# A change to a kernel

A Trainium2 kernel in raw Bass. Each change is traced through the code before it is run; then its result is given, and at the end why.

## The inputs

From the reference program:

~~~python
kernel_name = 'mk_decoder_postln_d1_seqx_r4_19af16'
~~~

The reference program's inputs, by name, type and shape:

~~~text
x: float32 [32, 128, 256]
ctx_2048: float32 [32, 128, 512]
mask_BxS2_fk1: float32 [32, 128]
L0_attn_Wq: float32 [256, 256]
L0_attn_Wk: float32 [256, 256]
L0_attn_Wv: float32 [256, 256]
L0_attn_conv_q: float32 [256, 4]
L0_attn_conv_k: float32 [256, 4]
L0_attn_conv_v: float32 [256, 4]
L0_attn_Wb: float32 [256, 4]
L0_attn_fir_s: float32 [256, 3]
L0_attn_fir_m: float32 [256, 15]
L0_attn_fir_l: float32 [256, 64]
L0_attn_gW1: float32 [5376, 512]
L0_attn_gb1: float32 [512]
L0_attn_gW2: float32 [512, 20]
L0_attn_gb2: float32 [20]
L0_attn_log_tau: float32 [4]
L0_attn_eps_logit: float32 [4, 5]
L0_attn_norm_w: float32 [64]
L0_attn_Wo: float32 [256, 256]
L0_xattn_W_src: float32 [512, 512]
L0_xattn_b_src: float32 [512]
L0_xattn_W_tgt: float32 [256, 256]
L0_xattn_b_tgt: float32 [256]
L0_xattn_W_out: float32 [256, 512]
L0_xattn_b_out: float32 [256]
L0_ffn_w_router: float32 [8, 256]
L0_ffn_wg: float32 [8, 256, 352]
L0_ffn_wu: float32 [8, 256, 352]
L0_ffn_wd: float32 [8, 352, 256]
L0_ffn_wg_s: float32 [256, 352]
L0_ffn_wu_s: float32 [256, 352]
L0_ffn_wd_s: float32 [352, 256]
~~~

## The kernel

This version passes the check below. Parts that the changes do not touch are left out, as marked.

~~~python
import math
import concourse.bass as bass
from concourse import mybir
from contextlib import ExitStack, contextmanager
B, L, D = 32, 128, 256
H, DV = 4, 64
NP = 5
TAPS = 4
FIRS = (3, 15, 64)
CTX = 512
XH, XD = 8, 32
GH = 512
NE, EH = 8, 352
KD = D // 128
BLK = 512
BB = BLK // L
NBLK = B * L // BLK
CB = 32
NC = L // CB
FC = 16
TC = FC // 2
HALF = L // 2
NFC = D // FC
SLOT_TILES = 2 * B + NE
HT = -(-EH // 128)
HR = [min(128, EH - 128 * t) for t in range(HT)]
# ... lines 27 to 31 left out
HK = DV // FC
# ... lines 33 to 36 left out
def pair_loop(eng, count, step):
    step(0, 0)
    step(0, 1)
    with eng.Fori(1, count // 2) as j:
        step(j, 0)
        step(j, 1)
def skewed_pair_loop(eng, count, early, late):
    early(0, 0)
    early(0, 1)
    late(0, 0)
    early(1, 0)
    late(0, 1)
    with eng.Fori(1, count // 2 - 1) as j:
        early(j, 1)
        late(j, 0)
        early(j + 1, 0)
        late(j, 1)
    last = count // 2 - 1
    early(last, 1)
    late(last, 0)
    late(last, 1)
def wide(ap, shape, axis):
    return ap.unsqueeze(axis).broadcast_to(shape)
def staged_pair_loop(eng, count, *stages):
# ... lines 61 to 63 left out
        for step, lag in stages:
# ... lines 65 to 74 left out
def unrolled(count, *stages):
    for n in range(count + max(lag for _, lag in stages)):
        for step, lag in stages:
            if 0 <= n - lag < count:
                step(n - lag)
# ... lines 80 to 94 left out
def value_tile(M, n):
    return M.value[:, :, bass.ds(n, 1), :].rearrange("p k b c -> p k (b c)")
def value_heads(M, n):
    return M.value[:, :, bass.ds(n, 1), :].rearrange("p (h k) b c -> p h k (b c)", k=HK)
def filtered_tile(M, n):
    return M.filtered[:, :, :, bass.ds(n, 1), :].rearrange("p f k b c -> p (f k) (b c)")
def filtered_heads(M, n):
    return M.filtered[:, :, :, bass.ds(n, 1), :].rearrange("p f (h k) b c -> p (f h) k (b c)", k=HK)
def chunks(ap):
    return ap.rearrange("p (k c) -> p k c", c=FC)
def over_chunks(ap, n):
    return wide(wide(ap, [128, n, HK], 2), [128, n, HK, FC], 3)
def build_constants(nc, M):
    with signals(nc) as signal, ExitStack() as ctx:
# ... lines 109 to 130 left out
        def _(pool):
            pool.memset(M.ident[:, :], 0.0).then_inc(zeroed, 1)
# ... lines 133 to 137 left out
            pool.affine_select(out=M.ident[:, :], in_=M.ident[:, :], compare_op=ALU.not_equal, fill=1.0,
# ... lines 139 to 142 left out
        def _(act):
# ... lines 144 to 146 left out
            act.activation(softp[:, 1, :], softp[:, 0, :], ACT.Exp, scale=-1.0).then_inc(act_step, 1)
            act.wait_ge(act_step, 2)
            act.activation(softp[:, 2, :], softp[:, 1, :], ACT.Ln, bias=1.0).then_inc(act_step, 1)
            act.activation(epsl[:, :, :], epsl[:, :, :], ACT.Exp, scale=-1.0).then_inc(act_step, 1)
        @block.vector
        def _(dve):
            steps = [0]
            def link(ins):
                steps[0] += 1
                ins.then_inc(dve_step, 1)
# ... lines 157 to 159 left out
                link(dve.tensor_scalar(M.wo[:, k, :], M.wo[:, k, :], norm_w[:, 0:1], None, ALU.mult))
            dve.wait_ge(act_step, 4)
            link(dve.tensor_scalar(logtau[:, :], logtau[:, :], 0.0, 0.5, ALU.max, ALU.add))
            link(dve.tensor_tensor(logtau[:, :], logtau[:, :], softp[:, 2, :], ALU.add))
            link(dve.reciprocal(M.inv_tau[:, :], logtau[:, :]))
            link(dve.tensor_scalar(epsl[:, :, :], epsl[:, :, :], 1.0, None, ALU.add))
            link(dve.reciprocal(epsl[:, :, :], epsl[:, :, :]))
            link(dve.tensor_scalar(M.floor[:, :, :], epsl[:, :, :], 0.2, None, ALU.mult))
            link(dve.tensor_reduce(M.keep[:, :], M.floor[:, :, :], AX.X, ALU.add))
            link(dve.tensor_scalar(M.keep[:, :], M.keep[:, :], -1.0, 1.0, ALU.mult, ALU.add))
# ... lines 170 to 176 stand in the diff
        def sem(name):
            return signal(name)
        wqkv = sb("wqkv", [128, 3, KD, D])
        taps = sb("conv_taps", [128, 3, KD, TAPS])
        wb = sb("wb", [128, KD, H])
        headsel = sb("headsel", [128, 2])
        xT = sb("xT_block", [128, 2, KD, BLK])
        conv = sb("conv_acc", [128, NT, BLK])
        qkv = sb("qkv_block", [128, 2, NT, BLK])
        squares = sb("qk_squares", [128, 2, 2 * KD, BLK])
        tanh_b = sb("tanh_beta", [128, 2, BB, H])
        ssq = sb("qk_ssq", [128, 2, BB, 2 * H])
        neg_decay = sb("neg_decay", [128, 2, BB, H])
# ... lines 190 to 256 stand in the diff
                        pe.matmul(psum[:, S_BANK, 12 * q + 2 * t:12 * q + 2 * t + 2], squares[:, u, t, tok],
                                  headsel[:, :], start=True, stop=True)
# ... lines 259 to 339 stand in the diff
            dve.wait_ge(taps_step, 1)
# ... lines 341 to 376 stand in the diff
                                  ALU.mult).then_inc(decay_step, 1)
                dve.wait_ge(decay_step, 3 * n + 2)
                dve.tensor_tensor(M.decay[:, here, :], M.beta_r[:, here, :], ssq[:, u, :, H:2 * H],
                                  ALU.mult).then_inc(decay_step, 1)
# ... lines 381 to 422 stand in the diff
                                   ALU.add).then_inc(gate_step, 1)
                done += 1
            pool.wait_ge(gate_step, done)
            pool.tensor_scalar(M.gw1s[:, :], gsum[:, 0, :], M.stat_scale[:, 0:1], None, ALU.mult)
def invert_and_filter(nc, M):
    NFIR = len(FIRS)
    with signals(nc) as signal, ExitStack() as ctx:
        def sb(name, shape):
            return ctx.enter_context(nc.sbuf_tensor(name, shape, fp32))
        def sem(name):
            return signal(name)
        nd = sb("neg_decay_blocks", [128, NC, CB, CB])
        inv = sb("inverses", [128, NC, CB, CB])
        prod = sb("products", [128, 2, 2, (CB - 1) * (CB - 1)])
        toep = sb("toep", [REACH, 2, NFIR, QUART, TC])
        window = sb("window", [REACH, 2, NQ, B, FC])
        psum = ctx.enter_context(nc.psum_tensor("fir_psum", [128, 2, FC, NQ * B], fp32))
        SHORT = HALF - 16
        PIECES = NFIR * NQ
        nd_in = sem("nd_in")
        inv_row = [sem(f"inv_row{g}") for g in range(2)]
        inv_mul = [sem(f"inv_mul{g}") for g in range(2)]
        inv_set = sem("inv_set")
        inv_stored = sem("inv_stored")
        blank = sem("window_blank")
        toep_in = [sem(f"toep_in{w}") for w in range(2)]
        window_in = [sem(f"window_in{u}") for u in range(2)]
        half_done = [sem(f"fir_half_done{w}") for w in range(2)]
        fir_kept = [sem(f"fir_kept{u}") for u in range(2)]
        block = ctx.enter_context(nc.Block())
        @block.sync
        def _(sp):
            sp.dma_start(nd[:, :, :, :], M.nd_dram.rearrange("b h (c i) j -> (b h) c i j", i=CB)).then_inc(nd_in, 16)
            sp.wait_ge(blank, 2)
            def load(j, u):
                n = 2 * j + u
                for w in range(2):
                    sp.wait_ge(half_done[w], n)
                    block_of = bass.ds(2 * n + w, 1)
# ... lines 462 to 465 left out
            def load_window(j, u):
                n = 2 * j + u
                chunk = bass.ds(n, 1)
                if not is_first(j):
                    sp.wait_ge(half_done[1], n - 1)
                for q in range(NQ):
                    first = max(0, QUART * q - HALF)
                    last = QUART * (q + 1)
                    sp.dma_start(window[REACH - (last - first):REACH, u, q, :, :].rearrange("p b c -> p (b c)"),
                                 M.value[first:last, chunk, :, :].rearrange("p k b c -> p (k b c)")).then_inc(window_in[u], 16)
# ... lines 476 to 479 left out
            with sp.Fori(1, NFC // 2) as j:
# ... lines 481 to 483 left out
            for g in range(2):
                sp.wait_ge(inv_row[g], CB - 1)
            sp.dma_start(M.inv_dram.rearrange("b h (c i) j -> (b h) c i j", i=CB), inv[:, :, :, :]).then_inc(inv_stored, 16)
# ... lines 487 to 492 left out
        def _(pe):
# ... lines 494 to 503 left out
            pair_loop(pe, NFC, filters)
        @block.scalar
        def _(act):
            def keep(j, u):
                n = 2 * j + u
                act.wait_ge(half_done[1], n + 1)
                for q in range(NQ):
                    for f in range(NFIR):
                        act.activation(M.filtered[q * QUART:(q + 1) * QUART, f, bass.ds(n, 1), :, :].rearrange("p k b c -> p (k b) c"),
                                       psum[f * QUART:(f + 1) * QUART, u, :, q * B:(q + 1) * B].rearrange("p c b -> p b c"),
                                       ACT.Copy).then_inc(fir_kept[u], 1)
            pair_loop(act, NFC, keep)
        @block.vector
        def _(dve):
            dve.memset(inv[:, :, :, :], 0.0).then_inc(inv_set, 1)
            dve.wait_ge(inv_set, 1)
            for c in range(NC):
                ins = dve.memset(inv[:, c, :, :].rearrange("p k i -> p (k i)")[:, 0:CB * CB:CB + 1], 1.0)
            ins.then_inc(inv_set, 1)
# ... lines 523 to 537 left out
def mix_paths(nc, M):
    P, W, PW = 2, DV * H, 2 * DV * H
    PAIRS = B // P
    with signals(nc) as signal, ExitStack() as ctx:
        def sb(name, shape):
            return ctx.enter_context(nc.sbuf_tensor(name, shape, fp32))
        qT = sb("qT_tiles", [128, KD, P * L])
        kT = sb("kT_tiles", [128, KD, P * L])
        xT = sb("xT_tiles", [128, KD, P * L])
# ... lines 547 to 572 left out
        psum = ctx.enter_context(nc.psum_tensor("mix_psum", [128, 8, 512], fp32))
# ... lines 574 to 580 left out
        gate_in = signal("gate_tiles_in")
# ... lines 582 to 630 left out
        def _(sp):
            sp.dma_start(gw1x[:, :, :], M.gw1_dram[0:D, :].rearrange("(k p) n -> p k n", p=128)).then_inc(gw1x_in, 16)
            sp.wait_ge(blank, 2)
            def load_keys(j, u):
                cols = bass.ds(P * L * (2 * j + u), P * L)
                sp.wait_ge(scores_mm, 2 * j + u)
                sp.dma_start(kT[:, :, :], M.kT_dram[:, cols].rearrange("(k p) n -> p k n", p=128)).then_inc(keys_in, 16)
                sp.dma_start(qT[:, :, :], M.qT_dram[:, cols].rearrange("(k p) n -> p k n", p=128)).then_inc(keys_in, 16)
            def inverse_rows(j, u, c):
                rows = slice(c * CB, c * CB + CB)
                return M.inv_dram[pairs(j, u), :, rows, :].rearrange("b h t c -> t (b h) c")
            def load_grams(j, u):
# ... lines 643 to 645 left out
                for c in range(NC):
                    rows = slice(c * CB, c * CB + CB)
                    sp.dma_start(inv[rows, :, :, rows].rearrange("t b h c -> t (b h) c"),
                                 inverse_rows(j, u, c)).then_inc(grams_in, 16)
            def load_solver(j, u):
                if not is_early(j, u, 2):
                    sp.wait_ge(rows_mm, NC * (2 * j + u - 1))
                for c in range(NC):
                    rows = slice(c * CB, c * CB + CB)
# ... lines 655 to 660 left out
            def load_x(j, u):
                cols = bass.ds(P * L * (2 * j + u), P * L)
                sp.wait_ge(residual_kept, 2 * j + u)
                sp.dma_start(x[:, :, :], M.x_dram[cols, :].rearrange("(b t) n -> t b n", t=L)).then_inc(x_in, 16)
            staged_pair_loop(sp, PAIRS, (load_solver, 1), (load_keys, 1), (load_gate, 1), (load_x, 3), (load_grams, 0))
        @block.tensor
        def _(pe):
            def scores(j, u):
# ... lines 669 to 671 left out
                for t in range(P):
                    for h in range(H):
                        rows = slice((h % 2) * DV, (h % 2) * DV + DV)
                        at = (2 * t + h // 2) * L
# ... lines 676 to 679 left out
            def cross_blocks(j, u):
# ... lines 681 to 685 left out
                for t in range(P):
                    for h in range(H):
                        at = h * (L - CB)
# ... lines 689 to 691 left out
            def solve_rows(c):
                rows = slice(c * CB, c * CB + CB)
                def step(j, u):
# ... lines 695 to 701 left out
                    for t in range(P):
                        for h in range(H):
                            at = t * W + h * DV
# ... lines 705 to 708 left out
            def delta_rows(j, u):
# ... lines 710 to 712 left out
                for t in range(P):
                    for h in range(H):
                        at = t * W + h * DV
# ... lines 716 to 724 left out
            def hidden_x(m):
                def step(j, u):
# ... lines 727 to 733 left out
                    at = (m % 2) * P * L
# ... lines 735 to 739 left out
            def hidden_stats(g):
                def step(j, u):
                    i = 2 * j + u
                    if g == 0:
                        pe.wait_ge(statT_kept, i + 1)
                    for m in (2 * g, 2 * g + 1):
                        at = (m % 2) * P * L
                        mm = pe.matmul(psum[:, GATE + g, at:at + P * L], M.gw1s[:, m * 128:m * 128 + 128], statT[:, :],
                                       start=False, stop=(m % 2 == 1))
                    mm.then_inc(hidden_mm, 1)
# ... lines 750 to 758 left out
            def mixedT(j, u):
# ... lines 760 to 762 left out
                for t in range(P):
                    for k in range(KD):
                        at = k * P * L + t * L
# ... lines 766 to 781 left out
        def _(act):
# ... lines 783 to 786 left out
            def keep_cross(j, u):
# ... lines 788 to 791 left out
                for c in range(1, NC):
                    rows = slice(0, c * CB)
# ... lines 794 to 797 left out
            def keep_rows(c):
                rows = slice(c * CB, c * CB + CB)
                def step(j, u):
                    i = 2 * j + u
                    act.wait_ge(rows_mm, NC * i + c + 1)
                    act.activation(xs[rows, u, :], psum[rows, SOLVE, :], ACT.Copy).then_inc(row_kept, 1)
# ... lines 804 to 821 left out
            def gelu(g):
                def step(j, u):
                    i = 2 * j + u
                    act.wait_ge(hidden_mm, 2 * i + g + 1)
                    act.wait_ge(logits_mm, i)
                    for m in (2 * g, 2 * g + 1):
                        at = (m % 2) * P * L
                        a = act.activation(hid[:, m, :], psum[:, GATE + g, at:at + P * L], ACT.Gelu, bias=M.gb1[:, m:m + 1])
                    a.then_inc(gelu_done, 1)
# ... lines 831 to 878 left out
                def step(j, u):
                    i = 2 * j + u
                    if not is_early(j, u, 2):
                        dve.wait_ge(statsT_mm, i - 1)
                    fir, val = filtered_heads(M, tile(j, u, t)), value_heads(M, tile(j, u, t))
                    for s, mag in ((0, False), (2, True)):
                        dve.tensor_reduce(stat[:, u, t, 0:12, s], fir, AX.XY, ALU.add, apply_absolute_value=mag)
                        dve.tensor_reduce(stat[:, u, t, 16:20, s], val, AX.XY, ALU.add, apply_absolute_value=mag)
# ... lines 887 to 1022 left out
def attend(nc, M):
# ... lines 1024 to 1027 left out
    with signals(nc) as signal, ExitStack() as ctx:
        def sb(name, shape):
            return ctx.enter_context(nc.sbuf_tensor(name, shape, fp32))
# ... lines 1031 to 1053 left out
        upd = sb("update", [128, P, D])
# ... lines 1055 to 1062 left out
        spsum = ctx.enter_context(nc.psum_tensor("score_psum", [128, 4, 512], fp32))
        psum = ctx.enter_context(nc.psum_tensor("attend_psum", [128, 4, 512], fp32))
        USES = ((("keys", 0), ("queries", 0), ("turn_x2", 4)),
                (("turn_x1", 0), ("output_x1", 0), ("values", 0), ("turn_update", 2)),
                (("probs10", 2), ("probs00", 2), ("average0", 2), ("router", 4)),
                (("output", 3), ("probs01", 2), ("probs11", 2), ("average1", 2)))
# ... lines 1069 to 1099 left out
        def bank(what, cols=slice(0, 512)):
# ... lines 1101 to 1221 left out
                def step(i):
                    pe.wait_ge(exp_done[t], i + 1)
                    wait_free(pe, what, i)
                    for h in range(4):
                        mm = pe.transpose(bank(what, slice(h * L, h * L + L)), sc[:, i % 2, t, 4 * half + h, :], M.ident[:, :])
                    mm.then_inc(filled[BANK[what]], 1)
# ... lines 1228 to 1230 left out
                def step(i):
                    wait_emptied(pe, f"probs{t}0", i)
                    wait_emptied(pe, f"probs{t}1", i)
                    wait_emptied(pe, "values", i)
                    wait_free(pe, what, i)
                    for h in range(XH):
                        at = 2 * (h % 4) + h // 4
                        mm = pe.matmul(bank(what, slice(h * (XD + 1), (h + 1) * (XD + 1))), scT[:, t, at, :],
                                       val[:, i % 2, t, h, :], start=True, stop=True)
                    mm.then_inc(filled[BANK[what]], 1)
# ... lines 1241 to 1301 left out
                def step(i):
                    act.wait_ge(shifted[t], i + 1)
                    act.activation(sc[:, i % 2, t, :, :], sc[:, i % 2, t, :, :], ACT.Exp).then_inc(exp_done[t], 1)
# ... lines 1305 to 1307 left out
                def step(i):
                    wait_filled(act, what, i)
                    wait_filled(act, f"average{t}", i - 1)
                    act.activation(scT[:, t, 4 * half:4 * half + 4, :].rearrange("p h t -> p (h t)"), bank(what), ACT.Copy
                                   ).then_inc(emptied[BANK[what]], 1)
# ... lines 1313 to 1342 left out
            def keep_values(i):
                wait_filled(dve, "values", i)
                wait_filled(dve, "average0", i - 2)
                wait_filled(dve, "average1", i - 2)
                dve.tensor_tensor(val[:, i % 2, :, :, 0:XD], bank("values").rearrange("p (b h d) -> p b h d", b=P, d=XD),
                                  wide(b_val[:, :].rearrange("p (h d) -> p h d", d=XD), [128, P, XH, XD], 1),
                                  ALU.add).then_inc(emptied[BANK["values"]], 1)
# ... lines 1350 to 1363 left out
                def step(i):
                    dve.wait_ge(scores_mm, i + 1)
                    dve.wait_ge(shut_made, i + 1)
                    wait_filled(dve, f"probs{t}0", i - 2)
                    wait_filled(dve, f"probs{t}1", i - 2)
                    raw = spsum[:, :, :].rearrange("p b (a k s) -> p (b a) k s", k=P, s=L)
                    dve.scalar_tensor_tensor(out=sc[:, i % 2, t, :, :], in0=raw[:, :, t, :], scalar=SCALE,
                                             in1=wide(shut[:, t * L:t * L + L], [128, XH, L], 1), op0=ALU.mult,
                                             op1=ALU.add).then_inc(scaled[t], 1)
                return step
            def max_scores(t):
                def step(i):
                    dve.wait_ge(scaled[t], i + 1)
                    dve.wait_ge(shifted[t], i)
                    dve.tensor_reduce(mx[:, t, :], sc[:, i % 2, t, :, :], AX.X, ALU.max).then_inc(max_done[t], 1)
# ... lines 1379 to 1381 left out
                def step(i):
                    wait_filled(dve, what, i)
                    av = bank(what, slice(0, XH * (XD + 1))).rearrange("p (h d) -> p h d", d=XD + 1)
                    dve.reciprocal(den[:, t, :], av[:, :, XD]).then_inc(den_done[t], 1)
                    dve.wait_ge(den_done[t], i + 1)
                    wait_filled(dve, "turn_update", i - 1)
                    dve.tensor_tensor(upd[:, t, :].rearrange("p (h d) -> p h d", d=XD), av[:, :, 0:XD],
                                      wide(den[:, t, :], [128, XH, XD], 2), ALU.mult).then_inc(emptied[BANK[what]], 1)
# ... lines 1390 to 1432 left out
                def step(i):
                    pool.wait_ge(max_done[t], i + 1)
                    pool.tensor_tensor(sc[:, i % 2, t, :, :], sc[:, i % 2, t, :, :], wide(mx[:, t, :], [128, XH, L], 2),
                                       ALU.subtract).then_inc(shifted[t], 1)
# ... lines 1437 to 1446 left out
    def __init__(self, nc, M, signal, ctx, name, first, psum=None):
        def sb(what, shape):
            return ctx.enter_context(nc.sbuf_tensor(f"{name}_{what}", shape, fp32))
        self.M, self.first = M, first
# ... lines 1451 to 1453 left out
        self.psum = ctx.enter_context(nc.psum_tensor(f"{name}_psum", [128, 6, BLK], fp32)) if psum is None else psum
        self.x2T_in = [signal(f"{name}_x2T_in{u}") for u in range(2)]
        self.chunk_mm = signal(f"{name}_chunk_mm")
        self.silu_done = signal(f"{name}_silu_done")
# ... lines 1458 to 1463 left out
        at = (self.first + i) * BLK
# ... lines 1465 to 1467 left out
        c, rows = HT * i + t, slice(0, HR[t])
# ... lines 1469 to 1472 left out
        for bank, w in ((self.GATE, self.M.wg), (self.UP, self.M.wu)):
# ... lines 1474 to 1477 left out
    def silu(self, act, i, t):
        c, rows = HT * i + t, slice(0, HR[t])
        act.wait_ge(self.chunk_mm, c + 1)
        if c >= 2:
            act.wait_ge(self.hid_done, c - 1)
        act.activation(self.gate[rows, c % 2, :], self.psum[rows, 2 * (c % 2) + self.GATE, :], ACT.Silu
                       ).then_inc(self.silu_done, 1)
    def hidden(self, dve, i, t):
        c, rows = HT * i + t, slice(0, HR[t])
# ... lines 1487 to 1507 left out
def route(nc, M):
    with signals(nc) as signal, ExitStack() as ctx:
        def sb(name, shape, dt=fp32):
            return ctx.enter_context(nc.sbuf_tensor(name, shape, dt))
        SET = 8
# ... lines 1513 to 1515 left out
        before = sb("before", [128, 128])
# ... lines 1517 to 1523 left out
        both = sb("hot_both", [128, B, NE])
# ... lines 1525 to 1772 left out
        def sb(name, shape):
            return ctx.enter_context(nc.sbuf_tensor(name, shape, fp32))
        def pair(name):
            return [signal(f"{name}{u}") for u in range(2)]
        rows = sb("unit_rows", [128, 2, D])
# ... lines 1778 to 1781 left out
        done = sb("unit_out", [128, 2, D])
        psum = ctx.enter_context(nc.psum_tensor("unit_psum", [128, 2, 4, 512], fp32))
# ... lines 1784 to 1859 left out
                def step(j, u):
                    chosen[what] = pe.value_load(M.expert_of[0:1, bass.ds(2 * j + u, 1)], min_val=0, max_val=NE - 1)
# ... lines 1862 to 1911 left out
            def silu(j, u):
                act.wait_ge(gate_mm[u], j + 1)
                act.wait_ge(hid_done[u], j)
                act.activation(gate[:, u, :], psum[:, u, GATE, 0:EH], ACT.Silu).then_inc(gate_done[u], 1)
# ... lines 1916 to 1997 left out
        def sb(name, shape, dt=fp32):
            return ctx.enter_context(nc.sbuf_tensor(name, shape, dt))
        M.value = sb("value", [128, NFC, B, FC])
        M.ident = sb("ident", [128, 128])
        M.minus_half = sb("minus_half", [128, 1])
# ... lines 2003 to 2025 left out
        M.logits = sb("router_logits", [128, B, NE])
        M.weight = sb("expert_weight", [128, B, 2])
        M.place = sb("row_of_token", [128, 2, B], mybir.dt.uint32)
        M.expert_of = sb("expert_of_unit", [128, SLOT_TILES], mybir.dt.uint32)
        M.token_of = sb("token_of_slot", [128, SLOT_TILES], mybir.dt.uint32)
        M.choice_of = sb("choice_of_slot", [128, SLOT_TILES], mybir.dt.uint32)
        M.x2 = sb("x2", [128, B, D])
        M.wg = sb("wg", [128, NE + 1, KD, EH])
        M.wu = sb("wu", [128, NE + 1, KD, EH])
        attend(nc, M)
        M.wd = sb("wd", [128, NE + 1, HT, D])
        M.base = M.value[:, :, :, :].rearrange("p k b c -> p (k b c)").rearrange("p (b d) -> p b d", d=D)
# ... lines 2038 to 2048 left out
    for i, (name, taps) in enumerate(zip(("attn_fir_s", "attn_fir_m", "attn_fir_l"), FIRS)):
# ... lines 2050 to 2069 left out
    M = Memory()
# ... lines 2071 to 2076 left out
    M.x_dram, M.xT_dram, M.ctxT_dram, M.mask_dram = ap["x"], ap["xT"], ap["ctxT"], ap["mask"]
    M.b_key_dram = ap["b_key"]
    M.wq_dram, M.wk_dram, M.wv_dram, M.wb_dram = ap["wq"], ap["wk"], ap["wv"], ap["wb"]
    M.conv_q_dram, M.conv_k_dram, M.conv_v_dram = ap["conv_q"], ap["conv_k"], ap["conv_v"]
    M.fir_dram, M.gw1_dram, M.gw1s_dram, M.gb1_dram = ap["fir"], ap["gw1"], ap["gw1s"], ap["gb1"]
    M.gw2_dram, M.gb2_dram, M.log_tau, M.eps_logit = ap["gw2"], ap["gb2"], ap["log_tau"], ap["eps_logit"]
    M.norm_w_dram, M.wo_dram, M.stat_scale_dram = ap["norm_w"], ap["wo"], ap["stat_scale"]
    M.w_srcT_dram, M.b_src_dram, M.w_tgtT_dram, M.b_tgt_dram = ap["w_srcT"], ap["b_src"], ap["w_tgtT"], ap["b_tgt"]
    M.w_outT_dram, M.b_out_dram, M.w_routerT_dram = ap["w_outT"], ap["b_out"], ap["w_routerT"]
    M.wg_dram, M.wu_dram, M.wd_dram = ap["wg"], ap["wu"], ap["wd"]
    M.wg_s_dram, M.wu_s_dram, M.wd_s_dram = ap["wg_s"], ap["wu_s"], ap["wd_s"]
    M.qT_dram = nc.dram_tensor("qT", [D, tokens], fp32).ap()
    M.kT_dram = nc.dram_tensor("kT", [D, tokens], fp32).ap()
    M.nd_dram = nc.dram_tensor("nd", [B, H, L, CB], fp32).ap()
    M.ndg_dram = nc.dram_tensor("ndg", [B, L, H * L], fp32).ap()
    M.inv_dram = nc.dram_tensor("inv", [B, H, L, CB], fp32).ap()
    M.x2T_dram = nc.dram_tensor("x2T", [D, tokens], fp32).ap()
    M.x2_dram = nc.dram_tensor("x2_rows", [tokens, D], fp32).ap()
    M.outs_dram = nc.dram_tensor("outs", [1 + 2 * tokens + SLOT_TILES * L, D], fp32).ap()
# ... lines 2096 to 2099 left out
~~~

## The check

Each version is built for the chip and then run in the instruction-level simulator with its race detector on. The run must end, and the outputs must be finite and agree with the reference within bounds. A version can fail by a data race, a semaphore race, a deadlock, NaN or inf, wrong values, a read of memory that it has not written, or a refusal by the build. The simulator fills memory that was never written with NaN and refuses most reads of bytes that still belong to an earlier tile.

## Change 1, to the kernel above

~~~diff
--- before.py
+++ after.py
@@ -170,7 +170,6 @@
 def project(nc, M):
     NT = 3 * KD
     PB = 4
-    USES = 2 * NT // PB
     with signals(nc) as signal, ExitStack() as ctx:
         def sb(name, shape):
             return ctx.enter_context(nc.sbuf_tensor(name, shape, fp32))
@@ -190,67 +189,93 @@
         ndG = sb("decay_gram", [128, 2, BB, H, L])
         GPART = DV // NBLK
         gsum = sb("gate_rows", [80, GPART, GH])
-        gpart = sb("gate_part", [80, 2, GPART, GH])
         psum = ctx.enter_context(nc.psum_tensor("proj_psum", [128, 8, BLK], fp32))
         V_BANK, S_BANK, G_BANK = PB, PB + 1, PB + 2
         weights_in = sem("weights_in")
         xT_in = [sem(f"xT_in{u}") for u in range(2)]
-        proj_done = sem("proj_done")
-        tap3_done = sem("tap3_done")
-        conv_done = [sem(f"conv_done{b}") for b in range(PB)]
-        silu_done = sem("silu_done")
+        proj_mm = [sem(f"proj_mm{p}") for p in range(3)]
+        taps_scaled = [sem(f"taps_scaled{p}") for p in range(3)]
+        conv_step = [sem(f"conv_step{p}") for p in range(3)]
+        conv_done = [sem(f"conv_done{p}") for p in range(3)]
+        silu_done = [sem(f"silu_done{p}") for p in range(3)]
+        squared = [sem(f"squares_done{p}") for p in range(2)]
+        small_mm = sem("small_mm")
+        tanh_step = sem("tanh_step")
+        tanh_done = sem("tanh_done")
+        ssq_kept = sem("ssq_kept")
+        norms_done = sem("norms_done")
+        decay_step = sem("decay_step")
+        decay_done = sem("decay_done")
+        vT_mm = [sem(f"vT_mm{g}") for g in range(2)]
+        v_kept = [sem(f"v_kept{g}") for g in range(2)]
+        gram_mm = [sem(f"gram_mm{g}") for g in range(2)]
+        gram_scaled = [sem(f"gram_scaled{g}") for g in range(2)]
         qk_stored = [sem(f"qk_stored{u}") for u in range(2)]
-        squares_done = sem("squares_done")
-        small_done = [sem(f"small_done{u}") for u in range(2)]
-        tanh_done = sem("tanh_done")
-        ssq_done = sem("ssq_done")
-        decay_done = sem("decay_done")
-        vT_done = sem("vT_done")
-        v_kept = sem("v_kept")
-        gram_done = [sem(f"gram_done{u}") for u in range(2)]
-        nd_done = sem("nd_done")
         nd_stored = [sem(f"nd_stored{u}") for u in range(2)]
-        norm_done = sem("norm_done")
-        decay_step = sem("decay_step")
+        gate_in = sem("gate_in")
+        gate_step = sem("gate_step")
         taps_step = sem("taps_step")
-        gate_in = [sem(f"gate_in{u}") for u in range(2)]
-        gate_step = sem("gate_step")
         sel_set = sem("sel_set")
         block = ctx.enter_context(nc.Block())
-        def bank_use(u, m):
-            return (NT * u + m) % PB, (NT * u + m) // PB
+        PAIRS = NT // 2
+        def pair_bank(n, p, m):
+            return 2 * ((PAIRS * n + p) % 2) + m
         @block.sync
         def _(sp):
+            def load_x(n):
+                u = n % 2
+                if n >= 2:
+                    sp.wait_ge(small_mm, n - 1)
+                    sp.wait_ge(proj_mm[2], n - 1)
+                sp.dma_start(xT[:, u, :, :], M.xT_dram[:, n * BLK:(n + 1) * BLK].rearrange("(k p) n -> p k n", p=128)
+                             ).then_inc(xT_in[u], 16)
+            def store_qk(n):
+                u = n % 2
+                for i, dst in enumerate((M.qT_dram, M.kT_dram)):
+                    sp.wait_ge(silu_done[i], n + 1)
+                    sp.dma_start(dst[:, n * BLK:(n + 1) * BLK].rearrange("(k p) n -> p k n", p=128),
+                                 qkv[:, u, KD * i:KD * i + KD, :]).then_inc(qk_stored[u], 16)
+            def store_decays(n):
+                u, here = n % 2, slice(BB * n, BB * n + BB)
+                for g in range(2):
+                    sp.wait_ge(gram_scaled[g], n + 1)
+                for c in range(NC):
+                    rows = slice(c * CB, c * CB + CB)
+                    sp.dma_start(M.nd_dram[here, :, rows, :].rearrange("b h t c -> t (b h) c"),
+                                 ndG[rows, u, :, :, rows].rearrange("t b h c -> t (b h) c")).then_inc(nd_stored[u], 16)
+                sp.dma_start(M.ndg_dram[here].rearrange("b t n -> t b n"),
+                             ndG[:, u, :, :, :].rearrange("t b h c -> t b (h c)")).then_inc(nd_stored[u], 16)
             for i, w in enumerate((M.wq_dram, M.wk_dram, M.wv_dram)):
                 sp.dma_start(wqkv[:, i, :, :], w.rearrange("(k p) n -> p k n", p=128)).then_inc(weights_in, 16)
             for i, w in enumerate((M.conv_q_dram, M.conv_k_dram, M.conv_v_dram)):
                 sp.dma_start(taps[:, i, :, :], w.rearrange("(k p) n -> p k n", p=128)).then_inc(weights_in, 16)
             sp.dma_start(wb[:, :, :], M.wb_dram.rearrange("(k p) n -> p k n", p=128)).then_inc(weights_in, 16)
-            def load_x(j, u):
-                sp.wait_ge(small_done[u], j)
-                sp.dma_start(xT[:, u, :, :],
-                             M.xT_dram[:, bass.ds((2 * j + u) * BLK, BLK)].rearrange("(k p) n -> p k n", p=128)
-                             ).then_inc(xT_in[u], 16)
-                sp.wait_ge(gate_step, 2 * j + u)
-                sp.dma_start(gpart[:, u, :, :], M.gw1s_dram[:, bass.ds((2 * j + u) * GPART, GPART), :]
-                             ).then_inc(gate_in[u], 16)
-            pair_loop(sp, NBLK, load_x)
+            unrolled(NBLK, (load_x, 0), (store_qk, 1), (store_decays, 3))
+            for u in range(2):
+                sp.wait_ge(qk_stored[u], 32 * (NBLK // 2))
+                sp.wait_ge(nd_stored[u], 16 * (NC + 1) * (NBLK // 2))
         @block.tensor
         def _(pe):
-            def projections(j, u):
-                pe.wait_ge(xT_in[u], 16 * (j + 1))
-                for m in range(NT):
-                    b, r = bank_use(u, m)
-                    pe.wait_ge(conv_done[b], USES * j + r)
-                    for k in range(KD):
-                        mm = pe.matmul(psum[:, b, :], wqkv[:, m // KD, k, (m % KD) * 128:(m % KD) * 128 + 128],
-                                       xT[:, u, k, :], start=(k == 0), stop=(k == KD - 1))
-                    mm.then_inc(proj_done, 1)
-            def derived(j, u):
-                n = 2 * j + u
-                pe.wait_ge(squares_done, 2 * KD * (n + 1))
+            def projections(p):
+                def step(n):
+                    u = n % 2
+                    pe.wait_ge(xT_in[u], 16 * (n // 2 + 1))
+                    before = PAIRS * n + p - 2
+                    if before >= 0:
+                        pe.wait_ge(conv_done[before % PAIRS], before // PAIRS + 1)
+                    for m in (2 * p, 2 * p + 1):
+                        for k in range(KD):
+                            mm = pe.matmul(psum[:, pair_bank(n, p, m % 2), :],
+                                           wqkv[:, m // KD, k, (m % KD) * 128:(m % KD) * 128 + 128],
+                                           xT[:, u, k, :], start=(k == 0), stop=(k == KD - 1))
+                    mm.then_inc(proj_mm[p], 1)
+                return step
+            def small(n):
+                u = n % 2
+                pe.wait_ge(squared[0], n + 1)
+                pe.wait_ge(squared[1], n + 1)
                 pe.wait_ge(tanh_done, n)
-                pe.wait_ge(ssq_done, n)
+                pe.wait_ge(ssq_kept, n)
                 for q in range(BB):
                     tok = slice(q * L, q * L + L)
                     for t in range(2 * KD):
@@ -259,81 +284,75 @@
                     for k in range(KD):
                         mm = pe.matmul(psum[:, S_BANK, 12 * q + 8:12 * q + 12], xT[:, u, k, tok], wb[:, k, :],
                                        start=(k == 0), stop=(k == KD - 1))
-                mm.then_inc(small_done[u], 1)
-                pe.wait_ge(silu_done, NT * (n + 1))
-                for g in range(BB // 2):
-                    pe.wait_ge(v_kept, 2 * n + g)
+                mm.then_inc(small_mm, 1)
+            def turn_values(g):
+                def step(n):
+                    pe.wait_ge(silu_done[2], n + 1)
+                    pe.wait_ge(v_kept[1 - g], n + g)
                     for q in (2 * g, 2 * g + 1):
                         for t in range(KD):
                             at = (q % 2) * D + t * 128
-                            mm = pe.transpose(psum[:, V_BANK, at:at + 128],
-                                              qkv[:, u, 2 * KD + t, q * L:q * L + L], M.ident[:, :])
-                    mm.then_inc(vT_done, 1)
-                    pe.wait_ge(nd_done, BB * n + 2 * g)
+                            mm = pe.transpose(psum[:, V_BANK, at:at + 128], qkv[:, n % 2, 2 * KD + t, q * L:q * L + L],
+                                              M.ident[:, :])
+                    mm.then_inc(vT_mm[g], 1)
+                return step
+            def grams(g):
+                def step(n):
+                    pe.wait_ge(silu_done[1], n + 1)
+                    pe.wait_ge(gram_scaled[1 - g], n + g)
                     for q in (2 * g, 2 * g + 1):
                         for h in range(H):
                             rows = slice((h % 2) * DV, (h % 2) * DV + DV)
                             at = (2 * (q % 2) + h // 2) * L
-                            kT = qkv[rows, u, KD + h // 2, q * L:q * L + L]
+                            kT = qkv[rows, n % 2, KD + h // 2, q * L:q * L + L]
                             mm = pe.matmul(psum[:, G_BANK + h % 2, at:at + L], kT, kT, start=True, stop=True)
-                    mm.then_inc(gram_done[u], 1)
+                    mm.then_inc(gram_mm[g], 1)
+                return step
             pe.wait_ge(weights_in, 7 * 16)
             pe.wait_ge(sel_set, 1)
-            skewed_pair_loop(pe, NBLK, projections, derived)
+            unrolled(NBLK, (projections(0), 0), (grams(1), 2), (small, 1), (projections(1), 0), (turn_values(0), 1),
+                     (projections(2), 0), (grams(0), 1), (turn_values(1), 1))
         @block.scalar
         def _(act):
+            def scaled_taps(p):
+                def step(n):
+                    act.wait_ge(proj_mm[p], n + 1)
+                    act.wait_ge(silu_done[p], n)
+                    for m in (2 * p, 2 * p + 1):
+                        act.activation(conv[:, m, :], psum[:, pair_bank(n, p, m % 2), :], ACT.Copy,
+                                       scale=taps[:, m // KD, m % KD, TAPS - 1:TAPS]).then_inc(taps_scaled[p], 1)
+                return step
+            def silus(p):
+                def step(n):
+                    u = n % 2
+                    act.wait_ge(conv_done[p], n + 1)
+                    if n >= 2:
+                        if p < 2:
+                            act.wait_ge(qk_stored[u], 32 * (n // 2))
+                            act.wait_ge(squared[p], n - 1)
+                            act.wait_ge(gram_mm[0], n - 1)
+                            act.wait_ge(gram_mm[1], n - 1)
+                        else:
+                            act.wait_ge(vT_mm[0], n - 1)
+                            act.wait_ge(vT_mm[1], n - 1)
+                    act.activation(qkv[:, u, 2 * p:2 * p + 2, :], conv[:, 2 * p:2 * p + 2, :], ACT.Silu).then_inc(silu_done[p], 1)
+                return step
+            def tanhs(n):
+                act.wait_ge(small_mm, n + 1)
+                if n >= 2:
+                    act.wait_ge(decay_done, n - 1)
+                act.activation(tanh_b[:, n % 2, :, :], psum[:, S_BANK, 0:12 * BB].rearrange("p (q c) -> p q c", c=12)[:, :, 8:12],
+                               ACT.Tanh, scale=0.5).then_inc(tanh_done, 1)
+            def keep_values(g):
+                def step(n):
+                    act.wait_ge(vT_mm[g], n + 1)
+                    act.activation(M.value[:, :, BB * n + 2 * g:BB * n + 2 * g + 2, :].rearrange("p k b c -> p b k c"),
+                                   psum[:, V_BANK, :].rearrange("p (q k c) -> p q k c", k=NFC, c=FC),
+                                   ACT.Copy).then_inc(v_kept[g], 1)
+                return step
             act.wait_ge(weights_in, 7 * 16)
-            def scaled_tap(j, u, m):
-                n = 2 * j + u
-                b, r = bank_use(u, m)
-                act.wait_ge(proj_done, NT * n + m + 1)
-                act.wait_ge(silu_done, NT * n)
-                act.activation(conv[:, m, :], psum[:, b, :], ACT.Copy,
-                               scale=taps[:, m // KD, m % KD, TAPS - 1:TAPS]).then_inc(tap3_done, 1)
-            def silu(j, u, m):
-                b, r = bank_use(u, m)
-                act.wait_ge(conv_done[b], USES * j + r + 1)
-                if m == 0:
-                    act.wait_ge(qk_stored[u], 32 * j)
-                    act.wait_ge(gram_done[u], 2 * j)
-                    act.wait_ge(squares_done, 2 * KD * 2 * j)
-                act.activation(qkv[:, u, m, :], conv[:, m, :], ACT.Silu).then_inc(silu_done, 1)
-            def convolved(j, u):
-                for m in range(NT + 2):
-                    if m < NT:
-                        scaled_tap(j, u, m)
-                    if m >= 2:
-                        silu(j, u, m - 2)
-            def small(j, u):
-                n = 2 * j + u
-                act.wait_ge(small_done[u], j + 1)
-                act.wait_ge(decay_done, n)
-                act.activation(tanh_b[:, u, :, :],
-                               psum[:, S_BANK, 0:12 * BB].rearrange("p (q c) -> p q c", c=12)[:, :, 8:12],
-                               ACT.Tanh, scale=0.5).then_inc(tanh_done, 1)
-                for g in range(2):
-                    act.wait_ge(vT_done, 2 * n + g + 1)
-                    act.activation(M.value[:, :, bass.ds(BB * n + 2 * g, 2), :].rearrange("p k b c -> p b k c"),
-                                   psum[:, V_BANK, :].rearrange("p (q k c) -> p q k c", k=NFC, c=FC),
-                                   ACT.Copy).then_inc(v_kept, 1)
-            def store_qk(j, u):
-                act.wait_ge(silu_done, NT * (2 * j + u) + 2 * KD)
-                for i, dst in enumerate((M.qT_dram, M.kT_dram)):
-                    act.dma_start(dst[:, bass.ds((2 * j + u) * BLK, BLK)].rearrange("(k p) n -> p k n", p=128),
-                                  qkv[:, u, KD * i:KD * i + KD, :]).then_inc(qk_stored[u], 16)
-            def store_decays(j, u):
-                n = 2 * j + u
-                act.wait_ge(nd_done, BB * (n + 1))
-                for c in range(NC):
-                    rows = slice(c * CB, c * CB + CB)
-                    act.dma_start(M.nd_dram[bass.ds(BB * n, BB), :, rows, :].rearrange("b h t c -> t (b h) c"),
-                                  ndG[rows, u, :, :, rows].rearrange("t b h c -> t (b h) c")).then_inc(nd_stored[u], 16)
-                act.dma_start(M.ndg_dram[bass.ds(BB * n, BB)].rearrange("b t n -> t b n"),
-                              ndG[:, u, :, :, :].rearrange("t b h c -> t b (h c)")).then_inc(nd_stored[u], 16)
-            staged_pair_loop(act, NBLK, (convolved, 0), (store_qk, 0), (small, 1), (store_decays, 2))
-            for u in range(2):
-                act.wait_ge(qk_stored[u], 32 * (NBLK // 2))
-                act.wait_ge(nd_stored[u], 16 * (NC + 1) * (NBLK // 2))
+            unrolled(NBLK, (scaled_taps(0), 0), (keep_values(1), 2), (silus(2), 1), (tanhs, 1), (scaled_taps(1), 0),
+                     (silus(0), 0), (keep_values(0), 1), (scaled_taps(2), 0), (silus(1), 0))
         @block.vector
         def _(dve):
             dve.memset(headsel[:, :], 0.0).then_inc(taps_step, 1)
@@ -341,36 +360,41 @@
             dve.memset(headsel[0:DV, 0:1], 1.0)
             dve.memset(headsel[DV:128, 1:2], 1.0).then_inc(sel_set, 1)
             dve.wait_ge(weights_in, 7 * 16)
-            def convolutions(j, u):
-                n = 2 * j + u
-                for m0 in range(0, NT, 2):
+            def convolutions(p):
+                def step(n):
                     for s in range(1, TAPS):
-                        for m in (m0, m0 + 1):
-                            b, _ = bank_use(u, m)
+                        for m in (0, 1):
                             if s == 1:
-                                dve.wait_ge(tap3_done, NT * n + m + 1)
+                                dve.wait_ge(taps_scaled[p], 2 * n + m + 1)
                             else:
-                                dve.wait_ge(taps_step, 1 + NT * (TAPS - 2) * n
-                                            + m0 * (TAPS - 2) + 2 * (s - 2) + (m - m0) + 1)
-                            acc = conv[:, m, :].rearrange("p (q t) -> p q t", t=L)
-                            raw = psum[:, b, :].rearrange("p (q t) -> p q t", t=L)
+                                dve.wait_ge(conv_step[p], 2 * (TAPS - 2) * n + 2 * (s - 2) + m + 1)
+                            c = 2 * p + m
+                            acc = conv[:, c, :].rearrange("p (q t) -> p q t", t=L)
+                            raw = psum[:, pair_bank(n, p, m), :].rearrange("p (q t) -> p q t", t=L)
                             ins = dve.scalar_tensor_tensor(
                                 out=acc[:, :, s:L], in0=raw[:, :, 0:L - s],
-                                scalar=taps[:, m // KD, m % KD, TAPS - 1 - s:TAPS - s],
+                                scalar=taps[:, c // KD, c % KD, TAPS - 1 - s:TAPS - s],
                                 in1=acc[:, :, s:L], op0=ALU.mult, op1=ALU.add)
-                            ins.then_inc(taps_step if s < TAPS - 1 else conv_done[b], 1)
-            def decays(j, u):
-                n = 2 * j + u
-                dve.wait_ge(small_done[u], j + 1)
+                            if s < TAPS - 1:
+                                ins.then_inc(conv_step[p], 1)
+                    ins.then_inc(conv_done[p], 1)
+                return step
+            def keep_squares(n):
+                dve.wait_ge(small_mm, n + 1)
+                if n >= 2:
+                    dve.wait_ge(decay_done, n - 1)
+                dve.tensor_scalar(ssq[:, n % 2, :, :],
+                                  psum[:, S_BANK, 0:12 * BB].rearrange("p (q c) -> p q c", c=12)[:, :, 0:8],
+                                  1e-6, None, ALU.add).then_inc(ssq_kept, 1)
+            def decays(n):
+                u, here = n % 2, slice(BB * n, BB * n + BB)
                 dve.wait_ge(tanh_done, n + 1)
-                dve.wait_ge(decay_done, n)
-                dve.tensor_scalar(ssq[:, u, :, :],
-                                  psum[:, S_BANK, 0:12 * BB].rearrange("p (q c) -> p q c", c=12)[:, :, 0:8],
-                                  1e-6, None, ALU.add).then_inc(ssq_done, 1)
-                here = bass.ds(BB * n, BB)
+                dve.wait_ge(norms_done, n + 1)
+                if n >= 2:
+                    for g in range(2):
+                        dve.wait_ge(gram_scaled[g], n - 1)
                 dve.tensor_scalar(tanh_b[:, u, :, :], tanh_b[:, u, :, :], 0.5, 0.5, ALU.mult,
                                   ALU.add).then_inc(decay_step, 1)
-                dve.wait_ge(norm_done, n + 1)
                 dve.tensor_copy(M.rq[:, here, :], ssq[:, u, :, 0:H])
                 dve.wait_ge(decay_step, 3 * n + 1)
                 dve.tensor_tensor(M.beta_r[:, here, :], tanh_b[:, u, :, :], ssq[:, u, :, H:2 * H],
@@ -381,42 +405,47 @@
                 dve.wait_ge(decay_step, 3 * n + 3)
                 dve.tensor_scalar(neg_decay[:, u, :, :], M.decay[:, here, :], -1.0, None,
                                   ALU.mult).then_inc(decay_done, 1)
-                dve.wait_ge(decay_done, n + 1)
-                dve.wait_ge(nd_stored[u], 16 * (NC + 1) * j)
-                for q in range(BB):
-                    dve.wait_ge(gram_done[u], 2 * j + q // 2 + 1)
-                    dve.tensor_tensor(ndG[:, u, q, :, :].rearrange("p (a b) t -> p b a t", b=2),
-                                      psum[:, G_BANK:G_BANK + 2, (q % 2) * 2 * L:(q % 2) * 2 * L + 2 * L]
-                                      .rearrange("p b (a t) -> p b a t", t=L),
-                                      wide(neg_decay[:, u, q, :].rearrange("p (a b) -> p b a", b=2),
-                                           [128, 2, 2, L], 3),
-                                      ALU.mult).then_inc(nd_done, 1)
-            skewed_pair_loop(dve, NBLK, convolutions, decays)
+            def scale_grams(g):
+                def step(n):
+                    u = n % 2
+                    dve.wait_ge(gram_mm[g], n + 1)
+                    dve.wait_ge(decay_done, n + 1)
+                    dve.wait_ge(nd_stored[u], 16 * (NC + 1) * (n // 2))
+                    for q in (2 * g, 2 * g + 1):
+                        at = (q % 2) * 2 * L
+                        ins = dve.tensor_tensor(ndG[:, u, q, :, :].rearrange("p (a b) t -> p b a t", b=2),
+                                                psum[:, G_BANK:G_BANK + 2, at:at + 2 * L].rearrange("p b (a t) -> p b a t", t=L),
+                                                wide(neg_decay[:, u, q, :].rearrange("p (a b) -> p b a", b=2), [128, 2, 2, L], 3),
+                                                ALU.mult)
+                    ins.then_inc(gram_scaled[g], 1)
+                return step
+            unrolled(NBLK, (convolutions(0), 0), (keep_squares, 1), (scale_grams(1), 2), (convolutions(1), 0), (decays, 1),
+                     (scale_grams(0), 1), (convolutions(2), 0))
         @block.gpsimd
         def _(pool):
-            def square_qk(j, u):
-                n = 2 * j + u
-                pool.wait_ge(small_done[u], j)
-                for t in range(2 * KD):
-                    pool.wait_ge(silu_done, NT * n + t + 1)
-                    pool.tensor_tensor(squares[:, u, t, :], qkv[:, u, t, :], qkv[:, u, t, :],
-                                       ALU.mult).then_inc(squares_done, 1)
-            def gate_rows(j, u):
-                pool.wait_ge(gate_in[u], 16 * (j + 1))
-                pool.wait_ge(gate_step, 2 * j + u + 1)
-                pool.tensor_tensor(gsum[:, :, :], gsum[:, :, :], gpart[:, u, :, :], ALU.add).then_inc(gate_step, 1)
-            def square_and_sum(j, u):
-                square_qk(j, u)
-                gate_rows(j, u)
-            def inverse_norms(j, u):
-                n = 2 * j + u
-                pool.wait_ge(ssq_done, n + 1)
+            def square(p):
+                def step(n):
+                    u = n % 2
+                    pool.wait_ge(silu_done[p], n + 1)
+                    pool.wait_ge(small_mm, max(n - 1, 0))
+                    pool.tensor_tensor(squares[:, u, 2 * p:2 * p + 2, :], qkv[:, u, 2 * p:2 * p + 2, :],
+                                       qkv[:, u, 2 * p:2 * p + 2, :], ALU.mult).then_inc(squared[p], 1)
+                return step
+            def inverse_norms(n):
+                u = n % 2
+                pool.wait_ge(ssq_kept, n + 1)
                 pool.tensor_tensor(ssq[:, u, :, :], ssq[:, u, :, :],
                                    wide(wide(M.minus_half[:, 0], [128, 2 * H], 1), [128, BB, 2 * H], 1),
-                                   ALU.pow).then_inc(norm_done, 1)
+                                   ALU.pow).then_inc(norms_done, 1)
+            def gate_rows(n):
+                pool.wait_ge(gate_in, 16 * n)
+                pool.dma_start(gsum[:, :, :], M.gw1s_dram[:, n * GPART:(n + 1) * GPART, :], accum_op=ALU.add,
+                               max_dma_last_dim=8192).then_inc(gate_in, 16)
             pool.memset(gsum[:, :, :], 0.0).then_inc(gate_step, 1)
-            skewed_pair_loop(pool, NBLK, square_and_sum, inverse_norms)
-            done = NBLK + 1
+            pool.wait_ge(gate_step, 1)
+            unrolled(NBLK, (gate_rows, 0), (inverse_norms, 1), (square(0), 0), (square(1), 0))
+            pool.wait_ge(gate_in, 16 * NBLK)
+            done = 1
             for half in (4, 2, 1):
                 pool.wait_ge(gate_step, done)
                 pool.tensor_tensor(gsum[:, 0:half, :], gsum[:, 0:half, :], gsum[:, half:2 * half, :],
~~~

### Trace

1. The hunks, in the diff's order.
- Constants: `USES` goes, as does `gpart`. New semaphores are mostly kept per pair p or per half g. `pair_bank(n, p, m)` replaces `bank_use`.
- SP: `load_x` stays, `store_qk` and `store_decays` move here; the three are unrolled with lags 0, 1, 3 (xT, qkv, ndG).
- PE: projections by pair into banks 0-3, `small` into bank 5, `turn_values` into bank 4, `grams` into banks 6-7.
- ACT: taps, silus, tanhs and value copies in a new order, with no DMAs.
- DVE: convolutions by pair, `keep_squares` split from `decays`, `scale_grams` by half.
- Pool: squares by pair, norms, and `gate_rows` as accumulating DMAs into gsum.

2. Sizes: KD=2, NT=6, BB=4, NBLK=8, PAIRS=3, NC=4, GPART=8. Banks 0-3 hold pairs, 4 is V, 5 is S, 6-7 are G: eight in all. About 45 semaphores stand against the 256 on the core, of which some are reserved. SBUF use falls by `gpart`.

3. Projection banks. The pair index is 3n+p and the banks are 2*((3n+p)%2)+m. Block 0 p=0 takes 0,1; p=1 takes 2,3; p=2 takes 0,1; block 1 p=0 takes 2,3. Does a write meet a reader of pair index-2? At n=1, p=0, `before`=1, so the wait is `conv_done[1]` >= 1. At n=7, p=2, `before`=21, so it is `conv_done[0]` >= 8. Each names the right pair, and the convolution had itself waited for the ACT tap read.

4. Convolution chain. s=1 waits `taps_scaled[p]` >= 2n+m+1, with two increments per block. `conv_step[p]` rises by 4 per block. s=2 waits 4n+1 and 4n+2, s=3 waits 4n+3 and 4n+4, and each names the preceding update of the same accumulator. `conv_done[p]` rides on the last instruction, m=1. Is m=0 finished then? The Trainium skill describes VectorE's queue as strict FIFO with a pipeline flush between ops, so the earlier op on the same engine is behind it. While DVE reads the m=0 bank, ACT may scale m=1, which is another bank.

5. conv reuse: `scaled_taps(p)(n)` waits `silu_done[p]` >= n. For p=2 the silu of block n-1 stands earlier in the same ACT step, so the wait is reachable.

6. qkv reuse. `silus` of block n with p<2 waits `qk_stored[u]` >= 32*(n//2), `squared[p]` >= n-1 and both `gram_mm` >= n-1. At n=2 these are 32, 1, 1, 1, covering block 0. p=2 waits both `vT_mm` >= n-1. All readers are covered. The stores of block n follow the silu that waited for block n-2's stores, so no two generations mix on `qk_stored[u]`.

7. xT reuse: `load_x(n)` waits `small_mm` and `proj_mm[2]` >= n-1. At n=2 both are 1, so block 0 is done with slot 0. `xT_in[u]` has at most one DMA outstanding.

8. V and G banks. `turn_values(0)(n)` waits `v_kept[1]` >= n and `turn_values(1)(n)` waits `v_kept[0]` >= n+1. The gram waits have the same form. Each half waits for the other half's last evacuation. Grams from partition halves 0-63 and 64-127 go to different banks through `G_BANK + h % 2`, so row tiles do not share a bank.

9. Bank 5. `small(n)` waits `tanh_done` >= n and `ssq_kept` >= n, so PE never meets a reader. Do the two readers meet each other? `tanhs(n)` on ACT and `keep_squares(n)` on DVE both wait `small_mm` >= n+1, and from n=2 also `decay_done` >= n-1. Before, DVE waited `tanh_done` >= n+1 first. In step 1 ACT runs `silus(2)(0)` then `tanhs(0)`, while DVE runs `convolutions(0)(1)` then `keep_squares(0)`. Its tap increments come earlier on ACT than the tanh, so nothing orders the two reads. Columns are disjoint, 0-7 against 8-11 of each 12, but the bank is one. The Trainium skill (PSUM) says ScalarE-read with VectorE-read on one bank and quadrant raises the collision on hardware. As data there is no conflict, since neither writes. Whether the detector counts two reads as a bank conflict is not shown. This stays open.

10. ssq, tanh_b and neg_decay. `keep_squares(n)` and `tanhs(n)` wait `decay_done` >= n-1 from n=2, which releases slot u from block n-2. `inverse_norms` waits `ssq_kept`, and `decays` waits `norms_done` and `tanh_done` >= n+1. `decay_step` counts 3n+1..3n+3 with three increments. neg_decay is rewritten only after both `gram_scaled[g]` >= n-1.

11. ndG: `scale_grams` waits `nd_stored[u]` >= 80*(n//2), and a store group adds 5*16=80. At n=2 it needs 80 from block 0. `store_decays` waits both halves at n+1. This closes.

12. Deadlock, middle step n=3.
- PE `projections(0)(3)` needs `load_x(3)`, which needs `small(1)` of PE step 2.
- `grams(1)(1)` needs `gram_scaled[0]` >= 2, DVE step 2.
- `small(2)` needs squares of block 2, Pool step 2.
- ACT `keep_values(1)(1)` needs PE step 2's last transposes.
- PE `turn_values(0)(2)` needs `silus(2)(2)`, early in ACT step 3, whose `conv_done[2]` >= 3 ended DVE step 2.
- DVE `scale_grams(1)(1)` precedes `convolutions(1)(3)`, and PE has issued those grams before `projections(1)(3)`.
- DVE `decays(2)` needs the tanh and Pool norms, both free by then.
- `scale_grams(0)(2)` needs `nd_stored[0]` >= 80, from SP step 3's `store_decays(0)`, which follows `load_x(3)` and `store_qk(2)`. That needs `silus(1)(2)` of ACT step 2.
All dependencies point backwards. First trips skip negative lags; the tail runs to SP step 10 with only lagged work, all of whose increments are issued.

13. `silus(0)(n)` needs `gram_mm[1]` >= n-1, which is `grams(1)(n-2)` in PE step n. PE reaches it after `projections(0)(n)`, whose conv_done[1] >= n was met in DVE step n-1. No cycle.

14. squares: `square(p)(n)` waits `small_mm` >= n-1, releasing slot u, and `small` waits both `squared`. This closes.

15. Gate rows. gsum is zeroed, and `wait_ge(gate_step, 1)` precedes the first DMA. Each DMA waits `gate_in` >= 16n, so accumulates are serial, as the Trainium skill (DMA) demands of accumulating DMAs on the same bytes. It is issued from GpSimd, where accumulation is allowed. A row is 8*512 floats; `max_dma_last_dim=8192` is a builder argument whose handling is not printed, though 8192 bytes would be 2048 fp32, the CCE limit. After 16*8=128 the tree runs with `done`=1 rising to 4, against 1+3 increments. The eight slices sum to the same result.

16. PE, ACT and DVE outputs are fenced by the block end, and SP waits for 128 on `qk_stored[u]` and 320 on `nd_stored[u]`, the issued totals. `tanh_step` is unused and harmless.

17. Weighing: counts, slots and order close everywhere. The riskiest new access is `keep_squares` reading bank 5 beside `tanhs`; both follow `small_mm` and the next write waits `tanh_done` and `ssq_kept`, which closes it as data. If reads alone count as a bank conflict, B follows. The accumulating DMA is the lesser risk, closed by `gate_in` >= 16n. The forecast is a pass, with B the main alternative.

Verdict before the run: it passes the check (chance of passing: 69 in 100).

### Result

The version failed with a data race.

~~~text
PsumBankConflict: PSUM bank conflict (core 0): Activation READ(proj_psum) and the earlier DVE READ(proj_psum) both use PSUM bank 5, partitions 0-31, and nothing orders them: the earlier instruction is DVE instruction #38 and engine Activation is only synchronized with DVE instructions through #31.
Prior Instruction I-1200 : DVE TensorScalarPtr wait:S[small_mm]>=1 out=[dt.float32@qk_ssq_set:[[64, 128], [1, 32]]] in=[dt.float32@proj_psum_set+2560:[[4096, 128], [12, 4], [1, 8]], 0.000001] op0=AluOpType.add reverse0=False op1=AluOpType.bypass reverse1=False apply_transpose=False is_tensor_scalar_addr=False is_scalar_tensor_tensor=False is_tensor_tensor_scan=False negate_second_output=False  update:S[ssq_kept]++1
Current Instruction I-909 : ACT Activation wait:S[small_mm]>=1 out=[dt.float32@tanh_beta_set:[[32, 128], [1, 16]]] in=[dt.float32@proj_psum_set+2568:[[4096, 128], [12, 4], [1, 4]], 0, 0.5, 0] func=ActivationFunctionType.Tanh  update:S[tanh_done]++1
~~~

## Trying a fix

Step 9 found it: ACT `tanhs(0)` and DVE `keep_squares(0)` both wait only `small_mm` >= 1 and read bank 5. DVE #38 is that read; #31 ends `convolutions(2)(0)`, the last DVE work ACT awaited, through `conv_done[2]`. The six instructions of `convolutions(0)(1)` lie between.

~~~diff
--- before.py
+++ after.py
@@ -382,4 +382,5 @@
             def keep_squares(n):
                 dve.wait_ge(small_mm, n + 1)
+                dve.wait_ge(tanh_done, n + 1)
                 if n >= 2:
                     dve.wait_ge(decay_done, n - 1)
~~~

The DVE read now follows the tanh of the same block, and `small` already waits for both readers before writing bank 5 again. No cycle arises: `tanhs(n)` needs `small(n)`, `silus(2)(n)` and `decays(n-2)`, all fed by DVE work that stands before `keep_squares(n)`. No count or space changes. The remaining risk is a second fault hidden behind this early one, chiefly in the accumulating gate DMAs or another unordered bank access. Chance of passing: 86 in 100.

The patched version passed the check.

The run confirms that the `tanh_done` wait orders the two reads of bank 5, and that nothing else in the change fails this check; the patched version was not run on a chip. It cures the fault. It forbids the overlap of the two bank 5 reads, which is the fault itself, and keeps the rest of the change. The `small_mm` wait beside it is now redundant, since `tanhs` already waits for it. The printed code of `project` shows no other unordered pair of readers on one bank.

## Why change 1 failed

The deciding rule is in the message, and the Trainium skill's PSUM page states it too: two engines on one bank and quadrant collide, reads against reads included. Before the change, `decays` waited for `tanh_done` ahead of this read, and that wait kept the two engines apart.

A chip is exposed too: by that page overlapping reads raise `PSUM_COLLISION` and mostly return wrong data. Whether these two short reads overlap on silicon was not run.

The trace in hindsight. Step 9 found the pair, the bank and the missing order, then wrote "Whether the detector counts two reads as a bank conflict is not shown." Step 17 then weighed it as "closes it as data" and forecast a pass. Its opening claim that "counts, slots and order close everywhere" was false, since step 9 had left these two reads unordered. The assumption was that two reads, having no conflict as data, would get through the check. The PSUM page cited in step 9 makes them an error all the same. The printed code showed that the old `tanh_done` wait ahead of the read had been dropped, which should have settled the forecast as a failure.

Step 4 leaned on the pipeline flush between VectorE ops to say the m=0 result is finished when `conv_done[p]` rises with m=1. The VectorE page says the flush is not a data-visibility fence, so that reason is weak. The patched version keeps the single increment and the checker accepts it; the chip was not run.

The runs showed no second fault. Steps 3, 6, 8 and 11, on which the bank and slot reuse rests, hold on recount.

To carry over. When a change splits or moves a PSUM read ahead of a wait, check every pair of engines that touch the same bank and quadrant, two readers on disjoint columns included, for semaphore waits that order them, directly or through other engines.
